# A change to a kernel

A Trainium2 kernel in raw Bass for eight cores. Each change is traced through the code before it is run; then its result is given, and at the end why.

## The inputs

From the reference program:

~~~python
kernel_name = 'mk_dlrm_tower_d1_rec_r8_a5f686'
~~~

The reference program's inputs, by name, type and shape, before any split over the cores:

~~~text
dense_ctx: float32 [512, 16]
ids: int32 [512, 64]
tbl_0: float32 [125000, 16]
tbl_1: float32 [1250, 16]
tbl_2: float32 [12500, 16]
tbl_3: float32 [1000, 16]
tbl_4: float32 [125000, 16]
tbl_5: float32 [1250, 16]
tbl_6: float32 [1000, 16]
tbl_7: float32 [125000, 16]
tbl_8: float32 [12500, 16]
tbl_9: float32 [125000, 16]
tbl_10: float32 [1000, 16]
tbl_11: float32 [12500, 16]
tbl_12: float32 [125000, 16]
tbl_13: float32 [1000, 16]
tbl_14: float32 [1000, 16]
tbl_15: float32 [12500, 16]
tbl_16: float32 [1000, 16]
tbl_17: float32 [125000, 16]
tbl_18: float32 [1250, 16]
tbl_19: float32 [1000, 16]
tbl_20: float32 [125000, 16]
tbl_21: float32 [125000, 16]
tbl_22: float32 [1000, 16]
tbl_23: float32 [1250, 16]
tbl_24: float32 [12500, 16]
tbl_25: float32 [125000, 16]
tbl_26: float32 [1000, 16]
tbl_27: float32 [125000, 16]
tbl_28: float32 [1000, 16]
tbl_29: float32 [125000, 16]
tbl_30: float32 [1250, 16]
tbl_31: float32 [1250, 16]
tbl_32: float32 [1250, 16]
tbl_33: float32 [125000, 16]
tbl_34: float32 [125000, 16]
tbl_35: float32 [125000, 16]
tbl_36: float32 [1000, 16]
tbl_37: float32 [12500, 16]
tbl_38: float32 [12500, 16]
tbl_39: float32 [12500, 16]
tbl_40: float32 [12500, 16]
tbl_41: float32 [1250, 16]
tbl_42: float32 [1250, 16]
tbl_43: float32 [1250, 16]
tbl_44: float32 [1000, 16]
tbl_45: float32 [1250, 16]
tbl_46: float32 [1000, 16]
tbl_47: float32 [1000, 16]
tbl_48: float32 [12500, 16]
tbl_49: float32 [1000, 16]
tbl_50: float32 [1250, 16]
tbl_51: float32 [1000, 16]
tbl_52: float32 [1000, 16]
tbl_53: float32 [1000, 16]
tbl_54: float32 [1250, 16]
tbl_55: float32 [1000, 16]
tbl_56: float32 [12500, 16]
tbl_57: float32 [1250, 16]
tbl_58: float32 [1000, 16]
tbl_59: float32 [12500, 16]
tbl_60: float32 [1250, 16]
tbl_61: float32 [1250, 16]
tbl_62: float32 [12500, 16]
tbl_63: float32 [12500, 16]
W_top1: float32 [400, 512]
b_top1: float32 [512]
W_top2: float32 [512, 256]
b_top2: float32 [256]
W_top3: float32 [256, 1]
L0_rec_W0: float32 [128, 4096]
L0_rec_b0: float32 [128]
L0_rec_W1: float32 [128, 8192]
L0_rec_b1: float32 [128]
L0_rec_W2: float32 [128, 8192]
L0_rec_b2: float32 [128]
~~~

## The kernel

This version passes the check below. Parts that the changes do not touch are left out, as marked.

~~~python
from contextlib import ExitStack
import concourse.bass as bass
from concourse import mybir
ALU = mybir.AluOpType
ACT = mybir.ActivationFunctionType
AX = mybir.AxisListType
F32 = mybir.dt.float32
I32 = mybir.dt.int32
U32 = mybir.dt.uint32
FR = mybir.dt.float32r
P = 128
CORES = 8
BATCH, FIELDS, EMBED, MAPS = 512 // CORES, 64, 16, 128
HID1, HID2 = 512, 256
KH1, KH2 = HID1 // P, HID2 // P
SAMPLES = 16
NBLOCKS = BATCH // SAMPLES
COLS = SAMPLES * EMBED
LOOKUPS = SAMPLES // 2
CHUNKS = 2
NCHUNKS = NBLOCKS * CHUNKS
CHUNK_SAMPLES = P // EMBED
BANK = 512
HT, FT = 16, 8
NI0, NJ = FIELDS // HT, FIELDS // FT
HALF = P // 2
PAIR = "pair"
# ... lines 28 to 32 left out
N_SECOND = sum(i != PAIR for i, _ in L1_TILES)
NGROUPS = len(L1_GROUPS)
RING = 3
GROUP_COLS = 4 * COLS
QUAD = BANK // MAPS
QUADS = FIELDS // QUAD
NQUADS = NCHUNKS * QUADS
BLOCK_QUADS = CHUNKS * QUADS
Z_BANKS = 5
WHOLE_QUADS = QUADS
POOL_QUADS = [1, 3, 6, 8, 11, 13]
POOL_QUADS_AT = {0: [], 1: [7, 10, 13], NCHUNKS - 1: [1, 3, 5, 7, 9]}
SCALED = 3
L1_AT = [[16, 18, 20, 22, 24], [13, 16, 19, 22, 25], [8, 12, 16, 20, 24]]
PRODUCT_AHEAD = 4
X1_AFTER, X0T_AFTER = 2, 4
FINISH_AT, GRAM_AT = 3, (6, 9)
RAW_PIECES, SPLIT_SLICES = 4, 8
SLICE = FIELDS * MAPS // SPLIT_SLICES
class Group:
    def __init__(self, c, x):
        self.c, self.x, self.tiles, self.n = c, x, L1_GROUPS[x], c * NGROUPS + x
        self.buf = self.n % RING
        self.first, self.last = x == 0, x == NGROUPS - 1
GROUPS = [Group(c, x) for c in range(NBLOCKS) for x in range(NGROUPS)]
GROUP_AT = {(g.c - 1) * BLOCK_QUADS + L1_AT[g.c - 1][g.x]: g for g in GROUPS if g.c}
PRODUCT_AT = {at - PRODUCT_AHEAD: g for at, g in GROUP_AT.items()}
X1_AT = {(c - 1) * BLOCK_QUADS + L1_AT[c - 1][-1] + X1_AFTER: c for c in range(1, NBLOCKS)}
X0T_AT = {(c - 1) * BLOCK_QUADS + L1_AT[c - 1][-1] + X0T_AFTER: c for c in range(1, NBLOCKS)}
def chunk_of(n):
    return n // QUADS
def first_field(n):
    return n % QUADS * QUAD
def by_pool(n):
    return n % QUADS in POOL_QUADS_AT.get(chunk_of(n), POOL_QUADS)
def pool_quads(end):
    return sum(by_pool(n) for n in range(end))
def dve_terms(end):
    return QUAD * (end - pool_quads(end))
# ... lines 72 to 78 left out
def taken_at(n):
    return pool_steps(n) + 1
def pool_quad(at):
    return next(n for n in range(NQUADS) if by_pool(n) and pool_quads(n) == at)
SET = 32
SIDE = P // SET
NSETS = BATCH // SET
L3_STEPS = FIELDS // SIDE
PIECES = 4
X0_BANKS = [("h", 0), ("f", 0), ("f", 2), ("f", 4), ("f", 6), ("h", 2)]
X0_ASKED = [3, 4, 5, 6, 6]
WARM_UP = 42
def dlrm_tower(nc, ins, out):
    with ExitStack() as ctx:
        def sb(name, shape, dt=F32):
            return ctx.enter_context(nc.sbuf_tensor(name, shape, dt))
        def ps(name, shape):
            return ctx.enter_context(nc.psum_tensor(name, shape, F32))
        def sem(name):
            return ctx.enter_context(nc.semaphore(name))
        w0 = sb("w0", [P, len(L1_TILES), P])
        w1_high = sb("w1_high", [P, FIELDS * MAPS], FR)
        w1_low = sb("w1_low", [P, FIELDS * MAPS], FR)
        w2 = sb("w2", [P, FIELDS, MAPS])
        w1_raw = w2[:, :, :].rearrange("p f o -> p (f o)")
        consts = sb("consts", [P, P + SET + 2 + 2 + KH2 + CHUNK_SAMPLES])
        ident, fold = consts[:, 0:P], consts[:, P:P + SET]
        pair_mask, bias02 = consts[:, P + SET:P + SET + 2], consts[:, P + SET + 2:P + SET + 4]
        wt3 = consts[:, P + SET + 4:P + SET + 4 + KH2]
        sample_mask = consts[:, P + SET + 4 + KH2:]
        bias1 = sb("bias1", [P, 2, MAPS])
        bias3_sum = sb("bias3_sum", [P, 1])
        ids = sb("ids", [P, NBLOCKS * LOOKUPS + 1], I32)
        table_rows = sb("table_rows", [P, NBLOCKS * LOOKUPS], I32)
        emb = sb("emb", [P, NBLOCKS * LOOKUPS, EMBED])
        x0f = sb("x0f", [P, NJ * COLS])
        x0h = sb("x0h", [P, NI0 * COLS])
        x0t = sb("x0t", [P, 2, CHUNKS, FIELDS])
        x0d = sb("x0d", [P, 2, CHUNKS, 2, FIELDS])
        prod = sb("prod", [P, RING, GROUP_COLS])
        w0_second = prod[:, :, :].rearrange("p r n -> p (r n)")[:, 0:N_SECOND * P].rearrange("p (n o) -> p n o", o=P)
        x1 = sb("x1", [P, COLS])
        x1_high = sb("x1_high", [P, 2, COLS], FR)
        x1_low = sb("x1_low", [P, 2, COLS], FR)
        scaled = sb("scaled", [P, SCALED, BANK])
        sums_dve = sb("sums_dve", [P, 2, 2, MAPS])
        sums_pool = sb("sums_pool", [P, 2, BANK])
        x2t = sb("x2t", [P, NCHUNKS, MAPS])
        gram = sb("gram", [P, FIELDS, BATCH])
        early = gram[:, :, :].rearrange("p f b -> p (f b)")
        sel_h = early[:, 0:2 * NI0 * P]
        sel_f = early[:, 2 * NI0 * P:2 * (NI0 + NJ) * P]
        part3 = sb("part3", [P, NSETS, MAPS])
        sums = sb("sums", [P, 3, BATCH])
        hid1 = sb("hid1", [P, KH1 * BATCH])
        hid2 = sb("hid2", [P, KH2 * BATCH])
        y = sb("y", [1, BATCH])
        dense = sb("dense", [EMBED + 1, BATCH])
# ... lines 137 to 139 left out
        x0h_dram = [nc.dram_tensor(f"x0h_dram{c}", (HT, NI0, COLS), F32, kind="Internal").ap() for c in range(NBLOCKS)]
        x0f_dram = [nc.dram_tensor(f"x0f_dram{c}", (FT, NJ, COLS), F32, kind="Internal").ap() for c in range(NBLOCKS)]
        l1_ps = ps("l1_ps", [P, BANK])
        z_ps = ps("z_ps", [P, Z_BANKS, BANK])
        g_ps = ps("g_ps", [P, 2, BANK])
        x0_ps = [z_ps[:, n, :] for n in range(Z_BANKS)] + [g_ps[:, 0, :]]
        t_ps = g_ps[:, 1, :]
        sum2_ps, hid1_ps = z_ps[:, 3, 0:BATCH], z_ps[:, 4, 0:KH1 * BATCH]
        l3_ps = [l1_ps[:, 0:MAPS], z_ps[:, 0, 0:MAPS]]
        sum3_ps, hid2_ps, y_ps = z_ps[:, 1, 0:BATCH], z_ps[:, 2, 0:KH2 * BATCH], z_ps[0:1, 3, 0:BATCH]
        last_gram_ps = [g_ps[:, 0, 0:P], g_ps[:, 1, 0:P], z_ps[:, 1, 0:P], z_ps[:, 2, 0:P]]
        ids_in, consts_in, bias1_in, rows_ready = sem("ids_in"), sem("consts_in"), sem("bias1_in"), sem("rows_ready")
        w0_in, mlp_in = sem("w0_in"), sem("mlp_in")
        raw_in = [sem(f"raw_in{n}") for n in range(RAW_PIECES)]
        w2_in = [sem(f"w2_in{n}") for n in range(PIECES)]
        w0_folded, w_high_ready, w_low_ready = sem("w0_folded"), sem("w_high_ready"), sem("w_low_ready")
        gathered = [sem(f"gathered{c}") for c in range(NBLOCKS)]
        x0_stored = [sem(f"x0_stored{c}") for c in range(NBLOCKS)]
        x0h_in = [sem(f"x0h_in{half}") for half in range(2)]
        x0f_in = [sem(f"x0f_in{half}") for half in range(2)]
        sel_h_ready, sel_f_ready, x0_spread, x0_copied = sem("sel_h_ready"), sem("sel_f_ready"), sem("x0_spread"), sem("x0_copied")
        x0t_filled, x0t_ready, x0d_ready = sem("x0t_filled"), sem("x0t_ready"), sem("x0d_ready")
        prod_ready, prod_used = sem("prod_ready"), sem("prod_used")
        x1_ready, x1_high_ready, x1_low_ready, sum1_done = sem("x1_ready"), sem("x1_high_ready"), sem("x1_low_ready"), sem("sum1_done")
        quad_done, dve_summed = sem("quad_done"), sem("dve_summed")
        scaled_ready, pool_summed = sem("scaled_ready"), sem("pool_summed")
        chunk_summed, x2_ready = sem("chunk_summed"), sem("x2_ready")
        gram_ps_done, gram_copied, gram_by_dve = sem("gram_ps_done"), sem("gram_copied"), sem("gram_by_dve")
        l3_filled, part3_ready, sum3_filled, sum3_done = sem("l3_filled"), sem("part3_ready"), sem("sum3_filled"), sem("sum3_done")
        sum2_filled, sum2_done = sem("sum2_filled"), sem("sum2_done")
        mlp_filled, mlp_ready, bias_ready, out_written = sem("mlp_filled"), sem("mlp_ready"), sem("bias_ready"), sem("out_written")
        block = ctx.enter_context(nc.Block())
        def lookups(c):
            return slice(c * LOOKUPS, (c + 1) * LOOKUPS)
        def samples(c):
            return slice(c * SAMPLES, (c + 1) * SAMPLES)
        def x0_tiles(n):
            kind, first = X0_BANKS[n]
            return (x0h if kind == "h" else x0f)[:, first * COLS:(first + 2) * COLS]
        def weight_slice(w, n):
            return w[:, n * SLICE:(n + 1) * SLICE]
        def quad_weights(w, n):
            return w[:, first_field(n) * MAPS:(first_field(n) + QUAD) * MAPS]
        def quad_bank(n):
            return z_ps[:, n % Z_BANKS, :]
# ... lines 185 to 187 left out
        def gram_of(k):
            return gram[:, :, k * CHUNK_SAMPLES:(k + 1) * CHUNK_SAMPLES].rearrange("h f (u v a) -> h v u a f", u=2, a=2)
# ... lines 190 to 194 left out
        def _(pool):
            def gather(c, q):
                nc.gpsimd.indirect_dma_start(
                    out=emb[:, q, :], out_offset=None, in_=ins["table"],
                    in_offset=bass.IndirectOffsetOnAxis(ap=table_rows[:, q:q + 1].bitcast(U32), axis=0)
                ).then_inc(gathered[c], 16)
            def weights_low(n):
                pool.wait_ge(w_high_ready, n + 1)
                nc.gpsimd.tensor_tensor(weight_slice(w1_low, n), weight_slice(w1_raw, n), weight_slice(w1_high, n).bitcast(F32),
                                        ALU.subtract).then_inc(w_low_ready, 1)
            pool.wait_ge(rows_ready, 1)
            for q in range(LOOKUPS):
                gather(0, q)
            pool.wait_ge(prod_ready, 1)
            for q in range(LOOKUPS, 2 * LOOKUPS):
                gather(1, q)
            for n in range(SPLIT_SLICES):
                weights_low(n)
            ahead = {QUADS + 2 * q: (2, 2 * LOOKUPS + q) for q in range(LOOKUPS)}
            ahead |= {BLOCK_QUADS + 2 * q: (3, 3 * LOOKUPS + q) for q in range(LOOKUPS)}
            steps = 0
            for n in range(NQUADS):
                if n in ahead:
                    pool.wait_ge(dve_summed, dve_terms(n))
                    gather(*ahead[n])
                k, at = chunk_of(n), pool_quads(n)
                place, last = at - pool_quads(k * QUADS), pool_quads((k + 1) * QUADS) - 1
                if not by_pool(n) or place == 0:
                    continue
                total = sums_pool[:, k % 2, :]
                if place > 1:
                    pool.wait_ge(pool_summed, steps)
                elif k >= 2:
                    pool.wait_ge(x2_ready, k - 1)
                pool.wait_ge(scaled_ready, at + 1)
                nc.gpsimd.tensor_tensor(total, total if place > 1 else scaled[:, (at - 1) % SCALED, :], scaled[:, at % SCALED, :],
                                        ALU.add).then_inc(pool_summed, 1)
                steps += 1
                if at == last:
                    for half in (2 * MAPS, MAPS):
                        pool.wait_ge(pool_summed, steps)
                        nc.gpsimd.tensor_tensor(total[:, 0:half], total[:, 0:half], total[:, half:2 * half], ALU.add).then_inc(pool_summed, 1)
                        steps += 1
        @block.sync
        def _(sp):
            sp.dma_start(ids[:, :], ins["ids"]).then_inc(ids_in, 16)
            sp.dma_start(consts[:, :], ins["consts"]).then_inc(consts_in, 16)
            sp.dma_start(w0[:, :, :], ins["w0_first"]).then_inc(w0_in, 16)
            sp.dma_start(w0_second, ins["w0_second"]).then_inc(w0_in, 16)
            def load_raw(n):
                fields = slice(n * FIELDS // RAW_PIECES, (n + 1) * FIELDS // RAW_PIECES)
                sp.dma_start(w2[:, fields, :], ins["w1"][:, fields, :]).then_inc(raw_in[n], 16)
            def store_x0(c):
                half = COLS // 2
                sp.wait_ge(gathered[c], 16 * LOOKUPS)
                for s in range(2):
                    rows = emb[s * FIELDS:(s + 1) * FIELDS, lookups(c), :].rearrange("f q d -> f (q d)")
                    for to in (x0h_dram[c], x0f_dram[c]):
                        sp.dma_start(to[:, :, s * half:(s + 1) * half].rearrange("r n k -> n r k"), rows).then_inc(x0_stored[c], 16)
            def spread_x0h(c, half):
                tiles, rows = NI0 // 2, x0h_dram[c]
                sp.dma_start(x0h[:, half * tiles * COLS:(half + 1) * tiles * COLS],
                             bass.AP(rows.tensor, rows.offset + half * tiles * COLS, [[NI0 * COLS, HT], [0, FT], [1, tiles * COLS]])
                             ).then_inc(x0h_in[half], 16)
            def spread_x0f(c, half):
                tiles, rows = NJ // 2, x0f_dram[c]
                sp.dma_start(x0f[:, half * tiles * COLS:(half + 1) * tiles * COLS],
                             bass.AP(rows.tensor, rows.offset + half * tiles * COLS, [[0, HT], [NJ * COLS, FT], [1, tiles * COLS]])
                             ).then_inc(x0f_in[half], 16)
            def spread_x0(c):
                sp.wait_ge(prod_ready, c * NGROUPS)
                sp.wait_ge(x0_stored[c], 16 * 4)
                spread_x0h(c, 0)
                spread_x0f(c, 0)
                spread_x0f(c, 1)
                spread_x0h(c, 1)
            load_raw(0)
            sp.dma_start(bias1[:, :, :], ins["bias1"]).then_inc(bias1_in, 16)
            sp.wait_ge(gathered[0], 16 * LOOKUPS)
            for n in range(1, RAW_PIECES):
                load_raw(n)
            store_x0(1)
            spread_x0(1)
            sp.wait_ge(w_low_ready, SPLIT_SLICES)
            sp.wait_ge(quad_done, WHOLE_QUADS)
            for n in range(PIECES):
                fields = slice(n * FIELDS // PIECES, (n + 1) * FIELDS // PIECES)
                sp.dma_start(w2[:, fields, :], ins["w2"][:, fields, :]).then_inc(w2_in[n], 16)
            store_x0(2)
            spread_x0(2)
            store_x0(3)
            spread_x0(3)
            sp.dma_start(dense[:, :], ins["dense"]).then_inc(mlp_in, 16)
            sp.dma_start(bias2[:, :], ins["bias2"]).then_inc(mlp_in, 16)
            sp.wait_ge(prod_ready, NBLOCKS * NGROUPS)
            sp.dma_start(wt1[:, 0:3, :], ins["wt1"].rearrange("(k p) n -> p k n", p=P)).then_inc(mlp_in, 16)
            sp.dma_start(wt1[0:EMBED + 1, 3, :], ins["wt1_dense"]).then_inc(mlp_in, 16)
            sp.dma_start(wt2, ins["wt2"].rearrange("(k p) n -> p k n", p=P)).then_inc(mlp_in, 16)
            sp.wait_ge(mlp_ready, 3)
            sp.dma_start(out.rearrange("b a -> a b"), y[0:1, :]).then_inc(out_written, 16)
            sp.wait_ge(out_written, 16)
        @block.vector
        def _(dve):
            dve.wait_ge(ids_in, 16)
            nc.vector.tensor_tensor(table_rows[:, :], ids[:, 0:NBLOCKS * LOOKUPS],
                                    ids[:, NBLOCKS * LOOKUPS:].to_broadcast([P, NBLOCKS * LOOKUPS]), ALU.add).then_inc(rows_ready, 1)
            dve.wait_ge(consts_in, 16)
            nc.vector.tensor_copy(sel_h.rearrange("p (n r) -> p n r", r=FT), ident.unsqueeze(2).to_broadcast([P, P, FT])).then_inc(sel_h_ready, 1)
            dve.wait_ge(w0_in, 16 * 2)
            n = 0
            for at, (i, j) in enumerate(L1_TILES):
                if i != PAIR:
                    rows = slice(HALF if j == 2 * i else 0, P)
                    nc.vector.tensor_tensor(w0[rows, at, :], w0[rows, at, :], w0_second[rows, n, :], ALU.add).then_inc(w0_folded, 1)
                    n += 1
            x0h_tiles = x0h[:, :].rearrange("p (n k) -> p n k", k=COLS)
            x0f_tiles = x0f[:, :].rearrange("p (n k) -> p n k", k=COLS)
            def to(g, rows, first, count):
                return prod[rows, g.buf, first * COLS:(first + count) * COLS].rearrange("p (n k) -> p n k", k=COLS)
            def product(g):
# ... lines 315 to 332 left out
                for s, (kind, i) in enumerate(g.tiles):
                    if kind == PAIR:
                        for rows, e in ((slice(HALF, P), i), (slice(0, HALF), i + 1)):
                            made = nc.vector.tensor_tensor(prod[rows, g.buf, s * COLS:(s + 1) * COLS], x0h_tiles[HALF:P, e, :],
                                                           x0f_tiles[HALF:P, 2 * e + 1, :], ALU.mult)
                made.then_inc(prod_ready, 1)
            def low_x1(c):
                dve.wait_ge(x1_high_ready, c + 1)
                if c >= 2:
                    dve.wait_ge(quad_done, (c - 1) * BLOCK_QUADS)
                nc.vector.tensor_tensor(x1_low[:, c % 2, :], x1[:, :], x1_high[:, c % 2, :].bitcast(F32), ALU.subtract).then_inc(x1_low_ready, 1)
                nc.vector.tensor_reduce(sums[:, 0, samples(c)], x1[:, :].rearrange("p (b d) -> p b d", d=EMBED), AX.X, ALU.add).then_inc(sum1_done, 1)
            def sum_quad(n):
                k = chunk_of(n)
                first = dve_terms(k * QUADS)
                if n % BLOCK_QUADS == 0:
                    dve.wait_ge(x0t_ready, n // BLOCK_QUADS + 1)
                if n % QUADS == 0 and k >= 2:
                    dve.wait_ge(x2_ready, k - 1)
                dve.wait_ge(quad_done, n + 1)
                for f in range(QUAD):
                    term = dve_terms(n) + f
                    total = sums_dve[:, k % 2, f % 2, :]
                    if term >= first + 2:
                        dve.wait_ge(dve_summed, term - 1)
                    nc.vector.scalar_tensor_tensor(total, quad_bank(n)[:, f * MAPS:(f + 1) * MAPS], scale_of(n, f),
                                                   total if term >= first + 2 else bias1[:, f, :], ALU.mult, ALU.add).then_inc(dve_summed, 1)
            def finish_x2(k):
                dve.wait_ge(dve_summed, all_terms(k))
                both = sums_dve[:, k % 2, 0, :], sums_dve[:, k % 2, 1, :]
                if all_steps(k) == all_steps(k - 1):
                    nc.vector.tensor_tensor(x2t[:, k, :], *both, ALU.add).then_inc(x2_ready, 1)
                    return
                nc.vector.tensor_tensor(both[0], *both, ALU.add).then_inc(chunk_summed, 1)
                dve.wait_ge(pool_summed, all_steps(k))
                dve.wait_ge(chunk_summed, sum(all_steps(e) > all_steps(e - 1) for e in range(k + 1)))
                nc.vector.tensor_tensor(x2t[:, k, :], both[0], sums_pool[:, k % 2, 0:MAPS], ALU.add).then_inc(x2_ready, 1)
            for g in GROUPS[:NGROUPS]:
                product(g)
            low_x1(0)
            dve.wait_ge(bias1_in, 16)
            for n in range(NQUADS):
                if not by_pool(n):
# ... lines 376 to 383 left out
            finish_x2(k)
            dve.wait_ge(gram_ps_done, 2 * k + 1)
            for r in (2, 3):
                nc.vector.tensor_copy(gram_of(k)[:, r % 2, r // 2], last_gram_ps[r].rearrange("h (a f) -> h a f", f=FIELDS)).then_inc(gram_by_dve, 1)
        @block.scalar
        def _(act):
            act.wait_ge(consts_in, 16)
            nc.scalar.activation(sel_f.rearrange("p (n h f) -> p n h f", h=HT, f=FT),
                                 ident.rearrange("p (n f) -> p n f", f=FT).unsqueeze(2).to_broadcast([P, 2 * NJ, HT, FT]),
                                 ACT.Copy).then_inc(sel_f_ready, 1)
            def weights_high(n):
                if n % (SPLIT_SLICES // RAW_PIECES) == 0:
                    act.wait_ge(raw_in[n * RAW_PIECES // SPLIT_SLICES], 16)
                nc.scalar.activation(weight_slice(w1_high, n), weight_slice(w1_raw, n), ACT.Copy).then_inc(w_high_ready, 1)
            def turned_x0(c):
                act.wait_ge(x0t_filled, c + 1)
                if c >= 2:
                    act.wait_ge(dve_summed, dve_terms((c - 1) * BLOCK_QUADS))
                    act.wait_ge(gram_ps_done, 2 * CHUNKS * (c - 1))
                turned = t_ps[:, 0:P].rearrange("p (s f) -> p s f", f=FIELDS)
                nc.scalar.activation(x0t[:, c % 2, :, :], turned, ACT.Copy).then_inc(x0t_ready, 1)
                for a in range(2):
                    made = nc.scalar.mul(x0d[:, c % 2, :, a, :], turned, pair_mask[:, a:a + 1])
                made.then_inc(x0d_ready, 1)
            def store_x1(c):
                act.wait_ge(prod_used, (c + 1) * NGROUPS)
                if c == 1:
                    act.wait_ge(quad_done, WHOLE_QUADS)
                if c:
                    act.wait_ge(x1_low_ready, c)
                    act.wait_ge(sum1_done, c)
                nc.scalar.activation(x1[:, :], l1_ps[:, 0:COLS], ACT.Identity, bias=bias02[:, 0:1]).then_inc(x1_ready, 1)
                act.wait_ge(x1_ready, c + 1)
                if c >= 2:
                    act.wait_ge(quad_done, (c - 1) * BLOCK_QUADS)
                nc.scalar.activation(x1_high[:, c % 2, :], x1[:, :], ACT.Copy).then_inc(x1_high_ready, 1)
            def scale_quad(n):
                at = pool_quads(n)
                if at >= SCALED:
                    old = pool_quad(at - SCALED)
                    act.wait_ge(pool_summed, taken_at(old))
                act.wait_ge(x0t_ready, n // BLOCK_QUADS + 1)
                act.wait_ge(quad_done, n + 1)
                for f in range(QUAD):
                    made = nc.scalar.mul(scaled[:, at % SCALED, f * MAPS:(f + 1) * MAPS], quad_bank(n)[:, f * MAPS:(f + 1) * MAPS], scale_of(n, f))
                made.then_inc(scaled_ready, 1)
            def store_gram(k):
                act.wait_ge(gram_ps_done, 2 * k + 2)
                for b in range(2):
                    nc.scalar.activation(gram_of(k)[:, b], g_ps[:, b, 0:2 * P].rearrange("h (u a f) -> h u a f", u=2, f=FIELDS),
                                         ACT.Copy).then_inc(gram_copied, 1)
            def store_part3(t):
                act.wait_ge(l3_filled, t + 1)
                nc.scalar.activation(part3[:, t, :], l3_ps[t], ACT.Copy).then_inc(part3_ready, 1)
            for n in range(len(X0_BANKS)):
                act.wait_ge(x0_spread, n + 1)
                nc.scalar.activation(x0_tiles(n), x0_ps[n], ACT.Copy).then_inc(x0_copied, 1)
            turned_x0(0)
            nc.scalar.mul(bias3_sum[:, :], bias02[:, 1:2], float(EMBED)).then_inc(bias_ready, 1)
            act.wait_ge(bias_ready, 1)
            for n in range(SPLIT_SLICES // 2):
                weights_high(n)
            store_x1(0)
            for n in range(SPLIT_SLICES // 2, SPLIT_SLICES):
                weights_high(n)
            for n in range(NQUADS):
                if by_pool(n):
                    scale_quad(n)
                if n in X1_AT:
                    store_x1(X1_AT[n])
                if n in X0T_AT:
                    turned_x0(X0T_AT[n])
                if n >= QUADS and n % QUADS == GRAM_AT[1] + 1:
                    store_gram(chunk_of(n) - 1)
            k = NCHUNKS - 1
            act.wait_ge(gram_ps_done, 2 * k + 1)
            for r in (0, 1):
                nc.scalar.activation(gram_of(k)[:, r % 2, r // 2], last_gram_ps[r].rearrange("h (a f) -> h a f", f=FIELDS), ACT.Copy).then_inc(gram_copied, 1)
            act.wait_ge(sum2_filled, 1)
            nc.scalar.activation(sums[:, 1, :], sum2_ps, ACT.Copy).then_inc(sum2_done, 1)
            for t in range(NSETS):
                store_part3(t)
            act.wait_ge(sum3_filled, NSETS)
            nc.scalar.activation(sums[:, 2, :], sum3_ps, ACT.Identity, bias=bias3_sum[:, 0:1]).then_inc(sum3_done, 1)
            act.wait_ge(mlp_filled, 1)
            nc.scalar.activation(hid1[:, :], hid1_ps, ACT.Relu).then_inc(mlp_ready, 1)
            act.wait_ge(mlp_filled, 2)
            nc.scalar.activation(hid2[:, :], hid2_ps, ACT.Relu).then_inc(mlp_ready, 1)
            act.wait_ge(mlp_filled, 3)
            nc.scalar.activation(y[:, :], y_ps, ACT.Copy).then_inc(mlp_ready, 1)
        @block.tensor
        def _(pe):
            def contract(g):
                if g.first and g.c:
                    pe.wait_ge(x1_ready, g.c)
                pe.wait_ge(prod_ready, g.n + 1)
                for s, t in enumerate(g.tiles):
                    mm = nc.tensor.matmul(l1_ps[:, 0:COLS], w0[:, L1_TILES.index(t), :], prod[:, g.buf, s * COLS:(s + 1) * COLS],
                                          start=g.first and s == 0, stop=g.last and s == len(g.tiles) - 1)
                mm.then_inc(prod_used, 1)
            def quad(n):
                c, s = n // BLOCK_QUADS, chunk_of(n) % CHUNKS
                chunk = slice(s * P, (s + 1) * P)
                if n >= Z_BANKS:
                    if by_pool(n - Z_BANKS):
                        pe.wait_ge(scaled_ready, pool_quads(n - Z_BANKS + 1))
                    else:
                        pe.wait_ge(dve_summed, dve_terms(n - Z_BANKS + 1))
                if n < WHOLE_QUADS:
                    pe.wait_ge(x1_ready, 1)
                    pe.wait_ge(raw_in[first_field(n) * RAW_PIECES // FIELDS], 16)
                    nc.tensor.matmul(quad_bank(n), x1[:, chunk], quad_weights(w1_raw, n), start=True, stop=True).then_inc(quad_done, 1)
                    return
                if n < 2 * QUADS:
                    pe.wait_ge(w_low_ready, first_field(n) * SPLIT_SLICES // FIELDS + 1)
                if n % BLOCK_QUADS == 0 or n == WHOLE_QUADS:
                    pe.wait_ge(x1_high_ready, c + 1)
                high, low = x1_high[:, c % 2, chunk], x1_low[:, c % 2, chunk]
                nc.tensor.matmul(quad_bank(n), high, quad_weights(w1_high, n), start=True, stop=False)
                nc.tensor.matmul(quad_bank(n), high, quad_weights(w1_low, n), start=False, stop=False)
                if n % BLOCK_QUADS == 0 or n == WHOLE_QUADS:
                    pe.wait_ge(x1_low_ready, c + 1)
                nc.tensor.matmul(quad_bank(n), low, quad_weights(w1_high, n), start=False, stop=True).then_inc(quad_done, 1)
            def turn_x0(c):
                pe.wait_ge(gathered[c], 16 * LOOKUPS)
                if c:
                    pe.wait_ge(gram_copied, 2 * (CHUNKS * c - 1))
                rows = emb[:, lookups(c), :].rearrange("p q d -> p (q d)")
                nc.tensor.transpose(t_ps[:, 0:P], rows, ident).then_inc(x0t_filled, 1)
            def make_gram(k, rs):
                c, s = k // CHUNKS, k % CHUNKS
                if 0 in rs:
                    pe.wait_ge(x2_ready, k + 1)
                    pe.wait_ge(gram_copied, 2 * k)
                    pe.wait_ge(x0d_ready, min(c + 1 + s, NBLOCKS))
                else:
                    pe.wait_ge(gram_ps_done, 2 * k + 1)
                for r in rs:
                    rows = slice(32 * r, 32 * r + 32)
                    to = g_ps[:, r % 2, r // 2 * P:(r // 2 + 1) * P] if k < NCHUNKS - 1 else last_gram_ps[r]
                    mm = nc.tensor.matmul(to, x2t[rows, k, :], x0d[rows, c % 2, s, :, :].rearrange("p a f -> p (a f)"), start=True, stop=True)
                mm.then_inc(gram_ps_done, 1)
            def sum_x2(k):
                return nc.tensor.matmul(sum2_ps[:, k * CHUNK_SAMPLES:(k + 1) * CHUNK_SAMPLES], x2t[:, k, :], sample_mask, start=True, stop=True,
                                        skip_group_check=True)
            def layer3(t, first, end):
                for e in range(first, end):
                    if t == 0 and e % (L3_STEPS // PIECES) == 0:
                        pe.wait_ge(w2_in[e * PIECES // L3_STEPS], 16)
                    for j in range(SIDE):
                        f = SIDE * e + j
                        mm = nc.tensor.matmul(l3_ps[t][j * SET:(j + 1) * SET, :], gram[:, f, t * SET:(t + 1) * SET], w2[:, f, :],
                                              start=e == 0, stop=e == L3_STEPS - 1)
                if end == L3_STEPS:
                    mm.then_inc(l3_filled, 1)
            def sum_side(t):
                pe.wait_ge(part3_ready, t + 1)
                nc.tensor.matmul(sum3_ps[:, t * SET:(t + 1) * SET], part3[:, t, :], fold, start=True, stop=True,
                                 skip_group_check=True).then_inc(sum3_filled, 1)
            def hidden1(n, stop=False):
                rows, rhs = (P, sums[:, n, :]) if n < 3 else (EMBED + 1, dense[:, :])
                for m in range(KH1):
                    mm = nc.tensor.matmul(hid1_ps[:, m * BATCH:(m + 1) * BATCH], wt1[0:rows, n, m * P:(m + 1) * P], rhs,
                                          start=n == 0 and m == 0, stop=stop, skip_group_check=True)
                if stop:
                    mm.then_inc(mlp_filled, 1)
            def hidden2(n):
                for m in range(KH2):
                    if n is None:
                        weights, rhs = bias2[:, m * P:(m + 1) * P], bias2[:, HID2:]
                    else:
                        weights, rhs = wt2[:, n, m * P:(m + 1) * P], hid1[:, n * BATCH:(n + 1) * BATCH]
                    mm = nc.tensor.matmul(hid2_ps[:, m * BATCH:(m + 1) * BATCH], weights, rhs, start=n is None and m == 0,
                                          stop=n == KH1 - 1, skip_group_check=True)
                if n == KH1 - 1:
                    mm.then_inc(mlp_filled, 1)
            def select_x0():
                pe.wait_ge(sel_h_ready, 1)
                pe.wait_ge(sel_f_ready, 1)
                pe.wait_ge(gathered[0], 16 * LOOKUPS)
                rows = emb[:, 0:LOOKUPS, :].rearrange("p q d -> p (q d)")
                for n, (kind, first) in enumerate(X0_BANKS):
                    for t in range(2):
                        for s in range(2):
                            tiles, at = (sel_h, s * NI0 + first + t) if kind == "h" else (sel_f, s * NJ + first + t)
                            to = x0_ps[n][:, (2 * t + s) * P:(2 * t + s + 1) * P]
                            mm = nc.tensor.matmul(to, tiles[:, at * P:(at + 1) * P], rows, start=True, stop=True)
                    mm.then_inc(x0_spread, 1)
            pe.wait_ge(consts_in, 16)
            for n in range(WARM_UP):
                nc.tensor.matmul(t_ps[:, 0:P], ident, ident, start=True, stop=True)
            select_x0()
            turn_x0(0)
            pe.wait_ge(w0_folded, N_SECOND)
            for g in GROUPS[:NGROUPS]:
                contract(g)
            for n in range(NQUADS):
# ... lines 581 to 583 left out
                    turn_x0(X0T_AT[n])
                if n >= QUADS and n % QUADS in GRAM_AT:
                    make_gram(chunk_of(n) - 1, [(0, 1), (2, 3)][GRAM_AT.index(n % QUADS)])
                quad(n)
            k = NCHUNKS - 1
            pe.wait_ge(gram_copied, 2 * k)
            pe.wait_ge(x0d_ready, NBLOCKS)
            layer3(0, 0, 6)
            pe.wait_ge(scaled_ready, pool_quads(NQUADS))
            pe.wait_ge(dve_summed, dve_terms(NQUADS - 3))
            for e in range(k):
                sum_x2(e)
            make_gram(k, (0, 1, 2, 3))
            sum_x2(k).then_inc(sum2_filled, 1)
            layer3(0, 6, L3_STEPS)
            pe.wait_ge(mlp_in, 16 * 5)
            pe.wait_ge(sum1_done, NBLOCKS)
            hidden1(0)
            hidden1(3)
            pe.wait_ge(gram_copied, 2 * k + 2)
            pe.wait_ge(gram_by_dve, 2)
            layer3(1, 0, L3_STEPS)
            hidden2(None)
            sum_side(0)
            sum_side(1)
            pe.wait_ge(sum2_done, 1)
            hidden1(1)
            pe.wait_ge(sum3_done, 1)
            hidden1(2, stop=True)
            pe.wait_ge(mlp_ready, 1)
# ... lines 614 to 619 left out
def kernel(**inputs):
# ... lines 621 to 633 left out
    consts = [np.eye(P, dtype=np.float32), (np.arange(P)[:, None] % SET == np.arange(SET)).astype(np.float32),
              (np.arange(P)[:, None] // EMBED % 2 == np.arange(2)).astype(np.float32)]
    arrays = {
# ... lines 637 to 640 left out
        "w2": w2.reshape(MAPS, MAPS, FIELDS).transpose(1, 2, 0),
        "bias1": np.broadcast_to(np.stack([a["L0_rec_b1"], np.zeros(MAPS, np.float32)]), (P, 2, MAPS)),
        "consts": np.concatenate(consts + [np.stack([a["L0_rec_b0"], a["L0_rec_b2"]], axis=1),
                                           a["W_top3"].reshape(KH2, P).T,
                                           (np.arange(P)[:, None] // EMBED == np.arange(CHUNK_SAMPLES)).astype(np.float32)], axis=1),
        "wt1": a["W_top1"][0:3 * MAPS], "wt1_dense": np.concatenate([a["W_top1"][3 * MAPS:], a["b_top1"][None]]),
        "wt2": a["W_top2"], "bias2": np.concatenate([a["b_top2"], np.ones(BATCH, np.float32)])[None],
    }
# ... lines 649 to 654 left out
        dense = np.concatenate([a["dense_ctx"][k * BATCH:(k + 1) * BATCH].T, np.ones((1, BATCH), np.float32)])
# ... lines 656 to 658 left out
    aps = {name: nc.dram_tensor(f"in_{name}", x.shape, mybir.dt.from_np(x.dtype), kind="ExternalInput").ap()
           for name, x in cores[0].items()}
    out = nc.dram_tensor("out", (BATCH, 1), F32, kind="ExternalOutput").ap()
# ... lines 662 to 665 left out
~~~

## The check

Each version is built for the chip and then run in the instruction-level simulator with its race detector on. The run must end, and the outputs must be finite and agree with the reference within bounds. A version can fail by a data race, a semaphore race, a deadlock, NaN or inf, wrong values, a read of memory that it has not written, or a refusal by the build. The simulator fills memory that was never written with NaN and refuses most reads of bytes that still belong to an earlier tile.

## Change 1, to the kernel above

~~~diff
--- before.py
+++ after.py
@@ -20,6 +20,7 @@
 CHUNKS = 2
 NCHUNKS = NBLOCKS * CHUNKS
 CHUNK_SAMPLES = P // EMBED
+PAIR_COLS = 2 * (FIELDS + 1)
 BANK = 512
 HT, FT = 16, 8
 NI0, NJ = FIELDS // HT, FIELDS // FT
@@ -40,14 +41,14 @@
 BLOCK_QUADS = CHUNKS * QUADS
 Z_BANKS = 5
 WHOLE_QUADS = QUADS
-POOL_QUADS = [1, 3, 6, 8, 11, 13]
-POOL_QUADS_AT = {0: [], 1: [7, 10, 13], NCHUNKS - 1: [1, 3, 5, 7, 9]}
+POOL_QUADS = [1, 3, 5, 7, 9, 11, 13]
+POOL_QUADS_AT = {0: [], 1: [6, 9, 11, 13], NCHUNKS - 1: [1, 3, 5, 7, 9, 11]}
 SCALED = 3
-L1_AT = [[16, 18, 20, 22, 24], [13, 16, 19, 22, 25], [8, 12, 16, 20, 24]]
-PRODUCT_AHEAD = 4
-X1_AFTER, X0T_AFTER = 2, 4
-FINISH_AT, GRAM_AT = 3, (6, 9)
-RAW_PIECES, SPLIT_SLICES = 4, 8
+L1_AT = [[17, 19, 21, 23, 25], [8, 12, 16, 20, 24], [8, 12, 16, 20, 24]]
+PRODUCT_AHEAD = 3
+X1_AFTER, X0T_AFTER = 2, 5
+FINISH_AT, GRAM_AT = 4, (6, 9)
+RAW_PIECES, SPLIT_SLICES, DVE_SLICES = 4, 8, 2
 SLICE = FIELDS * MAPS // SPLIT_SLICES
 class Group:
     def __init__(self, c, x):
@@ -85,6 +86,7 @@
 NSETS = BATCH // SET
 L3_STEPS = FIELDS // SIDE
 PIECES = 4
+L3_AMONG, HID1_AMONG = {5: (0, 4), 7: (4, 8), 9: (8, 12), 11: (12, 16)}, 14
 X0_BANKS = [("h", 0), ("f", 0), ("f", 2), ("f", 4), ("f", 6), ("h", 2)]
 X0_ASKED = [3, 4, 5, 6, 6]
 WARM_UP = 42
@@ -101,11 +103,10 @@
         w1_low = sb("w1_low", [P, FIELDS * MAPS], FR)
         w2 = sb("w2", [P, FIELDS, MAPS])
         w1_raw = w2[:, :, :].rearrange("p f o -> p (f o)")
-        consts = sb("consts", [P, P + SET + 2 + 2 + KH2 + CHUNK_SAMPLES])
+        consts = sb("consts", [P, P + SET + 2 + 2 + KH2])
         ident, fold = consts[:, 0:P], consts[:, P:P + SET]
         pair_mask, bias02 = consts[:, P + SET:P + SET + 2], consts[:, P + SET + 2:P + SET + 4]
-        wt3 = consts[:, P + SET + 4:P + SET + 4 + KH2]
-        sample_mask = consts[:, P + SET + 4 + KH2:]
+        wt3 = consts[:, P + SET + 4:]
         bias1 = sb("bias1", [P, 2, MAPS])
         bias3_sum = sb("bias3_sum", [P, 1])
         ids = sb("ids", [P, NBLOCKS * LOOKUPS + 1], I32)
@@ -114,7 +115,7 @@
         x0f = sb("x0f", [P, NJ * COLS])
         x0h = sb("x0h", [P, NI0 * COLS])
         x0t = sb("x0t", [P, 2, CHUNKS, FIELDS])
-        x0d = sb("x0d", [P, 2, CHUNKS, 2, FIELDS])
+        x0d = sb("x0d", [P, 2, CHUNKS, 2, FIELDS + 1])
         prod = sb("prod", [P, RING, GROUP_COLS])
         w0_second = prod[:, :, :].rearrange("p r n -> p (r n)")[:, 0:N_SECOND * P].rearrange("p (n o) -> p n o", o=P)
         x1 = sb("x1", [P, COLS])
@@ -124,12 +125,13 @@
         sums_dve = sb("sums_dve", [P, 2, 2, MAPS])
         sums_pool = sb("sums_pool", [P, 2, BANK])
         x2t = sb("x2t", [P, NCHUNKS, MAPS])
-        gram = sb("gram", [P, FIELDS, BATCH])
+        gram = sb("gram", [P, FIELDS + 1, BATCH])
+        sums2 = gram[:, FIELDS, :]
         early = gram[:, :, :].rearrange("p f b -> p (f b)")
         sel_h = early[:, 0:2 * NI0 * P]
         sel_f = early[:, 2 * NI0 * P:2 * (NI0 + NJ) * P]
         part3 = sb("part3", [P, NSETS, MAPS])
-        sums = sb("sums", [P, 3, BATCH])
+        sums = sb("sums", [P, 2, BATCH])
         hid1 = sb("hid1", [P, KH1 * BATCH])
         hid2 = sb("hid2", [P, KH2 * BATCH])
         y = sb("y", [1, BATCH])
@@ -143,11 +145,11 @@
         z_ps = ps("z_ps", [P, Z_BANKS, BANK])
         g_ps = ps("g_ps", [P, 2, BANK])
         x0_ps = [z_ps[:, n, :] for n in range(Z_BANKS)] + [g_ps[:, 0, :]]
-        t_ps = g_ps[:, 1, :]
-        sum2_ps, hid1_ps = z_ps[:, 3, 0:BATCH], z_ps[:, 4, 0:KH1 * BATCH]
+        t_ps = [g_ps[:, 1, 0:P]] + [l1_ps[:, COLS:COLS + P]] * (NBLOCKS - 1)
+        hid1_ps = l1_ps[:, P:P + KH1 * BATCH]
         l3_ps = [l1_ps[:, 0:MAPS], z_ps[:, 0, 0:MAPS]]
         sum3_ps, hid2_ps, y_ps = z_ps[:, 1, 0:BATCH], z_ps[:, 2, 0:KH2 * BATCH], z_ps[0:1, 3, 0:BATCH]
-        last_gram_ps = [g_ps[:, 0, 0:P], g_ps[:, 1, 0:P], z_ps[:, 1, 0:P], z_ps[:, 2, 0:P]]
+        last_gram_ps = [bank[:, 0:PAIR_COLS] for bank in (g_ps[:, 0, :], g_ps[:, 1, :], z_ps[:, 1, :], z_ps[:, 2, :])]
         ids_in, consts_in, bias1_in, rows_ready = sem("ids_in"), sem("consts_in"), sem("bias1_in"), sem("rows_ready")
         w0_in, mlp_in = sem("w0_in"), sem("mlp_in")
         raw_in = [sem(f"raw_in{n}") for n in range(RAW_PIECES)]
@@ -158,6 +160,7 @@
         x0h_in = [sem(f"x0h_in{half}") for half in range(2)]
         x0f_in = [sem(f"x0f_in{half}") for half in range(2)]
         sel_h_ready, sel_f_ready, x0_spread, x0_copied = sem("sel_h_ready"), sem("sel_f_ready"), sem("x0_spread"), sem("x0_copied")
+        ones_ready, w_low_by_dve = sem("ones_ready"), sem("w_low_by_dve")
         x0t_filled, x0t_ready, x0d_ready = sem("x0t_filled"), sem("x0t_ready"), sem("x0d_ready")
         prod_ready, prod_used = sem("prod_ready"), sem("prod_used")
         x1_ready, x1_high_ready, x1_low_ready, sum1_done = sem("x1_ready"), sem("x1_high_ready"), sem("x1_low_ready"), sem("sum1_done")
@@ -166,7 +169,6 @@
         chunk_summed, x2_ready = sem("chunk_summed"), sem("x2_ready")
         gram_ps_done, gram_copied, gram_by_dve = sem("gram_ps_done"), sem("gram_copied"), sem("gram_by_dve")
         l3_filled, part3_ready, sum3_filled, sum3_done = sem("l3_filled"), sem("part3_ready"), sem("sum3_filled"), sem("sum3_done")
-        sum2_filled, sum2_done = sem("sum2_filled"), sem("sum2_done")
         mlp_filled, mlp_ready, bias_ready, out_written = sem("mlp_filled"), sem("mlp_ready"), sem("bias_ready"), sem("out_written")
         block = ctx.enter_context(nc.Block())
         def lookups(c):
@@ -208,9 +210,9 @@
             pool.wait_ge(prod_ready, 1)
             for q in range(LOOKUPS, 2 * LOOKUPS):
                 gather(1, q)
-            for n in range(SPLIT_SLICES):
+            for n in range(DVE_SLICES, SPLIT_SLICES):
                 weights_low(n)
-            ahead = {QUADS + 2 * q: (2, 2 * LOOKUPS + q) for q in range(LOOKUPS)}
+            ahead = {QUADS - 1 + q: (2, 2 * LOOKUPS + q) for q in range(LOOKUPS)}
             ahead |= {BLOCK_QUADS + 2 * q: (3, 3 * LOOKUPS + q) for q in range(LOOKUPS)}
             steps = 0
             for n in range(NQUADS):
@@ -275,13 +277,14 @@
                 load_raw(n)
             store_x0(1)
             spread_x0(1)
-            sp.wait_ge(w_low_ready, SPLIT_SLICES)
+            store_x0(2)
+            spread_x0(2)
+            sp.wait_ge(w_low_by_dve, DVE_SLICES)
+            sp.wait_ge(w_low_ready, SPLIT_SLICES - DVE_SLICES)
             sp.wait_ge(quad_done, WHOLE_QUADS)
             for n in range(PIECES):
                 fields = slice(n * FIELDS // PIECES, (n + 1) * FIELDS // PIECES)
                 sp.dma_start(w2[:, fields, :], ins["w2"][:, fields, :]).then_inc(w2_in[n], 16)
-            store_x0(2)
-            spread_x0(2)
             store_x0(3)
             spread_x0(3)
             sp.dma_start(dense[:, :], ins["dense"]).then_inc(mlp_in, 16)
@@ -300,6 +303,8 @@
                                     ids[:, NBLOCKS * LOOKUPS:].to_broadcast([P, NBLOCKS * LOOKUPS]), ALU.add).then_inc(rows_ready, 1)
             dve.wait_ge(consts_in, 16)
             nc.vector.tensor_copy(sel_h.rearrange("p (n r) -> p n r", r=FT), ident.unsqueeze(2).to_broadcast([P, P, FT])).then_inc(sel_h_ready, 1)
+            nc.vector.tensor_copy(x0d[:, :, :, :, FIELDS].rearrange("p b s a -> p (b s) a"),
+                                  pair_mask.unsqueeze(1).to_broadcast([P, 2 * CHUNKS, 2])).then_inc(ones_ready, 1)
             dve.wait_ge(w0_in, 16 * 2)
             n = 0
             for at, (i, j) in enumerate(L1_TILES):
@@ -340,7 +345,8 @@
                 dve.wait_ge(x1_high_ready, c + 1)
                 if c >= 2:
                     dve.wait_ge(quad_done, (c - 1) * BLOCK_QUADS)
-                nc.vector.tensor_tensor(x1_low[:, c % 2, :], x1[:, :], x1_high[:, c % 2, :].bitcast(F32), ALU.subtract).then_inc(x1_low_ready, 1)
+                nc.vector.scalar_tensor_tensor(x1_low[:, c % 2, :], l1_ps[:, 0:COLS], bias02[:, 0:1], x1_high[:, c % 2, :].bitcast(F32),
+                                               ALU.add, ALU.subtract).then_inc(x1_low_ready, 1)
                 nc.vector.tensor_reduce(sums[:, 0, samples(c)], x1[:, :].rearrange("p (b d) -> p b d", d=EMBED), AX.X, ALU.add).then_inc(sum1_done, 1)
             def sum_quad(n):
                 k = chunk_of(n)
@@ -369,6 +375,10 @@
                 nc.vector.tensor_tensor(x2t[:, k, :], both[0], sums_pool[:, k % 2, 0:MAPS], ALU.add).then_inc(x2_ready, 1)
             for g in GROUPS[:NGROUPS]:
                 product(g)
+            for n in range(DVE_SLICES):
+                dve.wait_ge(w_high_ready, n + 1)
+                nc.vector.tensor_tensor(weight_slice(w1_low, n), weight_slice(w1_raw, n), weight_slice(w1_high, n).bitcast(F32),
+                                        ALU.subtract).then_inc(w_low_by_dve, 1)
             low_x1(0)
             dve.wait_ge(bias1_in, 16)
             for n in range(NQUADS):
@@ -384,7 +394,7 @@
             finish_x2(k)
             dve.wait_ge(gram_ps_done, 2 * k + 1)
             for r in (2, 3):
-                nc.vector.tensor_copy(gram_of(k)[:, r % 2, r // 2], last_gram_ps[r].rearrange("h (a f) -> h a f", f=FIELDS)).then_inc(gram_by_dve, 1)
+                nc.vector.tensor_copy(gram_of(k)[:, r % 2, r // 2], last_gram_ps[r].rearrange("h (a f) -> h a f", a=2)).then_inc(gram_by_dve, 1)
         @block.scalar
         def _(act):
             act.wait_ge(consts_in, 16)
@@ -400,10 +410,10 @@
                 if c >= 2:
                     act.wait_ge(dve_summed, dve_terms((c - 1) * BLOCK_QUADS))
                     act.wait_ge(gram_ps_done, 2 * CHUNKS * (c - 1))
-                turned = t_ps[:, 0:P].rearrange("p (s f) -> p s f", f=FIELDS)
+                turned = t_ps[c].rearrange("p (s f) -> p s f", f=FIELDS)
                 nc.scalar.activation(x0t[:, c % 2, :, :], turned, ACT.Copy).then_inc(x0t_ready, 1)
                 for a in range(2):
-                    made = nc.scalar.mul(x0d[:, c % 2, :, a, :], turned, pair_mask[:, a:a + 1])
+                    made = nc.scalar.mul(x0d[:, c % 2, :, a, 0:FIELDS], turned, pair_mask[:, a:a + 1])
                 made.then_inc(x0d_ready, 1)
             def store_x1(c):
                 act.wait_ge(prod_used, (c + 1) * NGROUPS)
@@ -430,7 +440,7 @@
             def store_gram(k):
                 act.wait_ge(gram_ps_done, 2 * k + 2)
                 for b in range(2):
-                    nc.scalar.activation(gram_of(k)[:, b], g_ps[:, b, 0:2 * P].rearrange("h (u a f) -> h u a f", u=2, f=FIELDS),
+                    nc.scalar.activation(gram_of(k)[:, b], g_ps[:, b, 0:2 * PAIR_COLS].rearrange("h (u a f) -> h u a f", u=2, a=2),
                                          ACT.Copy).then_inc(gram_copied, 1)
             def store_part3(t):
                 act.wait_ge(l3_filled, t + 1)
@@ -447,24 +457,23 @@
             for n in range(SPLIT_SLICES // 2, SPLIT_SLICES):
                 weights_high(n)
             for n in range(NQUADS):
-                if by_pool(n):
-                    scale_quad(n)
+                if n >= QUADS and n % QUADS == GRAM_AT[1] + 1:
+                    store_gram(chunk_of(n) - 1)
                 if n in X1_AT:
                     store_x1(X1_AT[n])
                 if n in X0T_AT:
                     turned_x0(X0T_AT[n])
-                if n >= QUADS and n % QUADS == GRAM_AT[1] + 1:
-                    store_gram(chunk_of(n) - 1)
+                if by_pool(n):
+                    scale_quad(n)
+                if n == NQUADS - QUADS + HID1_AMONG - 1:
+                    store_part3(0)
             k = NCHUNKS - 1
             act.wait_ge(gram_ps_done, 2 * k + 1)
             for r in (0, 1):
-                nc.scalar.activation(gram_of(k)[:, r % 2, r // 2], last_gram_ps[r].rearrange("h (a f) -> h a f", f=FIELDS), ACT.Copy).then_inc(gram_copied, 1)
-            act.wait_ge(sum2_filled, 1)
-            nc.scalar.activation(sums[:, 1, :], sum2_ps, ACT.Copy).then_inc(sum2_done, 1)
-            for t in range(NSETS):
-                store_part3(t)
+                nc.scalar.activation(gram_of(k)[:, r % 2, r // 2], last_gram_ps[r].rearrange("h (a f) -> h a f", a=2), ACT.Copy).then_inc(gram_copied, 1)
+            store_part3(1)
             act.wait_ge(sum3_filled, NSETS)
-            nc.scalar.activation(sums[:, 2, :], sum3_ps, ACT.Identity, bias=bias3_sum[:, 0:1]).then_inc(sum3_done, 1)
+            nc.scalar.activation(sums[:, 1, :], sum3_ps, ACT.Identity, bias=bias3_sum[:, 0:1]).then_inc(sum3_done, 1)
             act.wait_ge(mlp_filled, 1)
             nc.scalar.activation(hid1[:, :], hid1_ps, ACT.Relu).then_inc(mlp_ready, 1)
             act.wait_ge(mlp_filled, 2)
@@ -475,7 +484,8 @@
         def _(pe):
             def contract(g):
                 if g.first and g.c:
-                    pe.wait_ge(x1_ready, g.c)
+                    pe.wait_ge(x0d_ready, g.c)
+                    pe.wait_ge(x1_low_ready, g.c)
                 pe.wait_ge(prod_ready, g.n + 1)
                 for s, t in enumerate(g.tiles):
                     mm = nc.tensor.matmul(l1_ps[:, 0:COLS], w0[:, L1_TILES.index(t), :], prod[:, g.buf, s * COLS:(s + 1) * COLS],
@@ -495,7 +505,11 @@
                     nc.tensor.matmul(quad_bank(n), x1[:, chunk], quad_weights(w1_raw, n), start=True, stop=True).then_inc(quad_done, 1)
                     return
                 if n < 2 * QUADS:
-                    pe.wait_ge(w_low_ready, first_field(n) * SPLIT_SLICES // FIELDS + 1)
+                    at = first_field(n) * SPLIT_SLICES // FIELDS
+                    if at < DVE_SLICES:
+                        pe.wait_ge(w_low_by_dve, at + 1)
+                    else:
+                        pe.wait_ge(w_low_ready, at - DVE_SLICES + 1)
                 if n % BLOCK_QUADS == 0 or n == WHOLE_QUADS:
                     pe.wait_ge(x1_high_ready, c + 1)
                 high, low = x1_high[:, c % 2, chunk], x1_low[:, c % 2, chunk]
@@ -507,25 +521,23 @@
             def turn_x0(c):
                 pe.wait_ge(gathered[c], 16 * LOOKUPS)
                 if c:
-                    pe.wait_ge(gram_copied, 2 * (CHUNKS * c - 1))
+                    pe.wait_ge(x1_low_ready, c + 1)
                 rows = emb[:, lookups(c), :].rearrange("p q d -> p (q d)")
-                nc.tensor.transpose(t_ps[:, 0:P], rows, ident).then_inc(x0t_filled, 1)
+                nc.tensor.transpose(t_ps[c], rows, ident).then_inc(x0t_filled, 1)
             def make_gram(k, rs):
                 c, s = k // CHUNKS, k % CHUNKS
                 if 0 in rs:
                     pe.wait_ge(x2_ready, k + 1)
                     pe.wait_ge(gram_copied, 2 * k)
-                    pe.wait_ge(x0d_ready, min(c + 1 + s, NBLOCKS))
+                    pe.wait_ge(x0d_ready, c + 1)
+                    pe.wait_ge(ones_ready, 1)
                 else:
                     pe.wait_ge(gram_ps_done, 2 * k + 1)
                 for r in rs:
                     rows = slice(32 * r, 32 * r + 32)
-                    to = g_ps[:, r % 2, r // 2 * P:(r // 2 + 1) * P] if k < NCHUNKS - 1 else last_gram_ps[r]
+                    to = g_ps[:, r % 2, r // 2 * PAIR_COLS:(r // 2 + 1) * PAIR_COLS] if k < NCHUNKS - 1 else last_gram_ps[r]
                     mm = nc.tensor.matmul(to, x2t[rows, k, :], x0d[rows, c % 2, s, :, :].rearrange("p a f -> p (a f)"), start=True, stop=True)
                 mm.then_inc(gram_ps_done, 1)
-            def sum_x2(k):
-                return nc.tensor.matmul(sum2_ps[:, k * CHUNK_SAMPLES:(k + 1) * CHUNK_SAMPLES], x2t[:, k, :], sample_mask, start=True, stop=True,
-                                        skip_group_check=True)
             def layer3(t, first, end):
                 for e in range(first, end):
                     if t == 0 and e % (L3_STEPS // PIECES) == 0:
@@ -541,7 +553,7 @@
                 nc.tensor.matmul(sum3_ps[:, t * SET:(t + 1) * SET], part3[:, t, :], fold, start=True, stop=True,
                                  skip_group_check=True).then_inc(sum3_filled, 1)
             def hidden1(n, stop=False):
-                rows, rhs = (P, sums[:, n, :]) if n < 3 else (EMBED + 1, dense[:, :])
+                rows, rhs = [(P, sums[:, 0, :]), (P, sums2), (P, sums[:, 1, :]), (EMBED + 1, dense[:, :])][n]
                 for m in range(KH1):
                     mm = nc.tensor.matmul(hid1_ps[:, m * BATCH:(m + 1) * BATCH], wt1[0:rows, n, m * P:(m + 1) * P], rhs,
                                           start=n == 0 and m == 0, stop=stop, skip_group_check=True)
@@ -571,7 +583,7 @@
                     mm.then_inc(x0_spread, 1)
             pe.wait_ge(consts_in, 16)
             for n in range(WARM_UP):
-                nc.tensor.matmul(t_ps[:, 0:P], ident, ident, start=True, stop=True)
+                nc.tensor.matmul(g_ps[:, 1, 0:P], ident, ident, start=True, stop=True)
             select_x0()
             turn_x0(0)
             pe.wait_ge(w0_folded, N_SECOND)
@@ -584,29 +596,26 @@
                     turn_x0(X0T_AT[n])
                 if n >= QUADS and n % QUADS in GRAM_AT:
                     make_gram(chunk_of(n) - 1, [(0, 1), (2, 3)][GRAM_AT.index(n % QUADS)])
+                if n >= NQUADS - QUADS and n % QUADS in L3_AMONG:
+                    pe.wait_ge(gram_copied, 2 * CHUNKS * (NBLOCKS // 2))
+                    pe.wait_ge(x0d_ready, NBLOCKS)
+                    layer3(0, *L3_AMONG[n % QUADS])
+                if n == NQUADS - QUADS + HID1_AMONG:
+                    pe.wait_ge(part3_ready, 1)
+                    pe.wait_ge(mlp_in, 16 * 5)
+                    pe.wait_ge(sum1_done, NBLOCKS)
+                    hidden1(0)
+                    hidden1(3)
                 quad(n)
             k = NCHUNKS - 1
-            pe.wait_ge(gram_copied, 2 * k)
-            pe.wait_ge(x0d_ready, NBLOCKS)
-            layer3(0, 0, 6)
             pe.wait_ge(scaled_ready, pool_quads(NQUADS))
-            pe.wait_ge(dve_summed, dve_terms(NQUADS - 3))
-            for e in range(k):
-                sum_x2(e)
             make_gram(k, (0, 1, 2, 3))
-            sum_x2(k).then_inc(sum2_filled, 1)
-            layer3(0, 6, L3_STEPS)
-            pe.wait_ge(mlp_in, 16 * 5)
-            pe.wait_ge(sum1_done, NBLOCKS)
-            hidden1(0)
-            hidden1(3)
             pe.wait_ge(gram_copied, 2 * k + 2)
             pe.wait_ge(gram_by_dve, 2)
             layer3(1, 0, L3_STEPS)
             hidden2(None)
             sum_side(0)
             sum_side(1)
-            pe.wait_ge(sum2_done, 1)
             hidden1(1)
             pe.wait_ge(sum3_done, 1)
             hidden1(2, stop=True)
@@ -641,8 +650,7 @@
         "w2": w2.reshape(MAPS, MAPS, FIELDS).transpose(1, 2, 0),
         "bias1": np.broadcast_to(np.stack([a["L0_rec_b1"], np.zeros(MAPS, np.float32)]), (P, 2, MAPS)),
         "consts": np.concatenate(consts + [np.stack([a["L0_rec_b0"], a["L0_rec_b2"]], axis=1),
-                                           a["W_top3"].reshape(KH2, P).T,
-                                           (np.arange(P)[:, None] // EMBED == np.arange(CHUNK_SAMPLES)).astype(np.float32)], axis=1),
+                                           a["W_top3"].reshape(KH2, P).T], axis=1),
         "wt1": a["W_top1"][0:3 * MAPS], "wt1_dense": np.concatenate([a["W_top1"][3 * MAPS:], a["b_top1"][None]]),
         "wt2": a["W_top2"], "bias2": np.concatenate([a["b_top2"], np.ones(BATCH, np.float32)])[None],
     }
~~~

### Trace

1. The diff in order.
- Constants: `PAIR_COLS` = 130; new pool quad lists; `L1_AT`, `PRODUCT_AHEAD` 3, `X0T_AFTER` 5, `FINISH_AT` 4, `DVE_SLICES` 2, `L3_AMONG`, `HID1_AMONG` 14.
- SBUF: `consts` loses `sample_mask`; `x0d` gets a 65th column; `gram` a 65th row, `sums2`; `sums` shrinks to 2.
- PSUM: `t_ps` is a list, entry 0 in `g_ps` bank 1, the others `l1_ps[:, 256:384]`; `hid1_ps` is `l1_ps[:, 128:384]`; `last_gram_ps` is 130 wide.
- Semaphores: `ones_ready` and `w_low_by_dve` in, the `sum2` pair out.
- Pool: low slices 2..7; block-2 gathers at n = 15..22.
- SP: block-2 store and spread come before the `w2` load.
- DVE: mask column write, two low slices, `low_x1` from PSUM.
- ACT: loop order, `store_part3(0)` at n = 125.
- PE: new waits, layer 3 and the start of hidden layer 1 among the last quads.
- Host: `consts` array narrowed.

2. Does SBUF grow? Per partition: `gram` +64·4 = 256, `x0d` +8·4 = 32, `consts` −8·4 = 32, `sums` −64·4 = 256. Net zero. The host array drops the same 8 columns, and `wt3 = consts[:, P + SET + 4:]` is the remaining KH2 = 2.

3. Does column 64 give the x2 sums? `pair_mask[p, a]` is 1 where p//16%2 == a. In 32 rows starting at 32r, the product with `x2t` sums the 16 embedding rows of sample a. The copy target is `h v u a f` with f = 65, so the value reaches `gram[:, 64, sample]`. The source, 260 columns split with u=2, a=2, also gives f = 65. The bank holds 512, so columns 130..259 fit. `hidden1` maps n=1 to `sums2`, n=2 to `sums[:, 1, :]`, which ACT now writes. The values agree.

4. Who writes column 64 before PE reads it? DVE, over `[P, (b s), a]`: the strides 260 and 130 merge. `make_gram` waits `ones_ready` 1. ACT writes only `0:FIELDS`, so the elements are disjoint and column 64 survives each refill.

5. Is the `l1_ps` bank kept to one engine at a time? Block 1: contracts at PE n = 17..25. ACT's `store_x1(1)` at 27 waits `prod_used`, reads PSUM, then increments `x1_ready`, `x1_high_ready`. DVE's `low_x1(1)` waits `x1_high_ready` 2 and then reads PSUM. PE's `turn_x0(1)` at 30 waits `x1_low_ready` 2. ACT's `turned_x0(1)` waits `x0t_filled` 2. The first contract of block 2, n = 40, waits `x0d_ready` 2 and `x1_low_ready` 2. The last block has its transpose at 93; `layer3` starts at 117 behind `x0d_ready` 4, which follows `x0t_filled` 4 and so `x1_low_ready` 4. The Trainium skill's PSUM page says two engines in one bank and quadrant collide even for reads; these waits separate every pair.

6. Is `low_x1` legal and right? Its inputs are one PSUM tensor, a pointer scalar and `x1_high`; both SBUF inputs start at partition 0. It computes (l1 + bias) − high, what `x1 − high` was. The bank still holds l1, by step 5.

7. The gram wait fell from `min(c + 1 + s, NBLOCKS)` to `c + 1`. Does anything in `g_ps[1]` lose its guard? Of the transposes only `t_ps[0]` lies there, and `x0d_ready` 1 covers its reader. Refills of `x0d` for c = 2 wait `gram_ps_done` 4, meaning grams 0 and 1 are made; c = 3 waits 8.

8. Layer 3 early: `gram_copied` 8 means four chunks copied, samples 0..31, which set 0 reads. Steps (0,4)…(12,16) cover L3_STEPS = 16 at n = 117, 119, 121, 123, and `w2_in` is waited at e = 0, 4, 8, 12. Does another start clear the open group's bits in `l1_ps`? Quads use `z_ps`, grams `g_ps`; the last transpose was at 93. No. `l3_filled` 1 is met at PE 123, ACT reads at 125, and PE at 126 waits `part3_ready` 1 before `hidden1(0)` starts in that bank. Its one start clears the bank's bits; the other three column ranges then overwrite, and the following terms add. Layer 3 set 1 is in z bank 0, so the partial sum stays.

9. Low slices: PE in chunk 1 needs slice (n%16)//2. Slices 0, 1 wait `w_low_by_dve` 1, 2; slice 2 waits `w_low_ready` 1; slice 7 waits 6. Pool increments six times. SP waits 2 and 6 and `quad_done` 16 before overwriting the raw weights. All readers of `w1_raw` are covered.

10. Can the new orders lock? Block-1 products fall at DVE 14, 16, 18, 20, 22. The product at 20 reuses a buffer contracted at PE 17; assuming ring waits, in the unseen `product`, that is earlier. SP's `spread_x0(2)` waits `prod_ready` 10, at DVE 22; its data is needed at 37. `spread_x0(3)` waits 15, at DVE 53, needed at 69. PE 30 waits on `low_x1(1)`; its call is unseen, and at DVE 27 it would need only ACT 27. ACT 30 takes `turned_x0` before `scale_quad(30)`, matching PE's transpose before its quad. `finish_x2` at index 4, if called at `FINISH_AT`, precedes the gram at 6. `store_gram` at 10 waits for PE index 9. No cycle.

11. Pool ring: chunk 1 has quads 22, 25, 27, 29. ACT's fourth scale, n = 29, waits until 22 is taken, by Pool's step at 25. Pool's gather at 22 waits DVE terms below 22, available. Seven-quad chunks reuse a slot six quads later. `pool_steps` is left out; its callers are generic in the list lengths, the new 4, 6, 7. Keys 15..22 and 32..46 do not overlap.

12. End banks: quads 125, 126, 127 use z 0, 1, 2 and are DVE's; `x2_ready` 8 follows their reads, before the last gram writes z 1, 2. Quad 123 (z 3) is ACT's, covered by `scaled_ready`. Sum 3, hidden 2 and layer 3 set 1 follow `gram_copied` 16 and `gram_by_dve` 2; copies total 14 + 2. The removed `sum2` waits guarded only removed buffers. DVE and ACT interleave elements of `gram`, disjointly.

13. Weighing: no fault was found. The riskiest new access is the transpose and the DVE read sharing the `l1_ps` bank, closed by `pe.wait_ge(x1_low_ready, c + 1)` and `pe.wait_ge(x0d_ready, g.c)`. The remaining doubt is the unseen placement of `low_x1` and `pool_steps`. The forecast is a pass.

Verdict before the run: it passes the check (chance of passing: 86 in 100).

### Result

The version passed the check. It also gave the right result on a Trainium2 chip.

## Why change 1 passed

A near version deadlocked:

~~~text
DeadlockException: Deadlock detected!
simulate(): machine quiescent with 21 timeline(s) still parked — deadlock:
  core 0 I-1366: parked on SemWait { wait: SyncWait { sync_type: semaphore, id: 144, ant_name: Some("quad_done"), wait_mode: sem_ge_imm, wait_value: Some(30), wait_reg: None }, receive_overhead_ns: 8 }
  core 0 I-153: parked on SemWait { wait: SyncWait { sync_type: semaphore, id: 146, ant_name: Some("scaled_ready"), wait_mode: sem_ge_imm, wait_value: Some(4), wait_reg: None }, receive_overhead_ns: 35 }
[cut]
~~~

From that version to this one:

~~~diff
--- before.py
+++ after.py
@@ -506,5 +506,9 @@
                     return
                 if n < 2 * QUADS:
-                    pe.wait_ge(w_low_ready, first_field(n) * SPLIT_SLICES // FIELDS + 1)
+                    at = first_field(n) * SPLIT_SLICES // FIELDS
+                    if at < DVE_SLICES:
+                        pe.wait_ge(w_low_by_dve, at + 1)
+                    else:
+                        pe.wait_ge(w_low_ready, at - DVE_SLICES + 1)
                 if n % BLOCK_QUADS == 0 or n == WHOLE_QUADS:
                     pe.wait_ge(x1_high_ready, c + 1)
~~~

The change splits the low-weight work. Pool now runs `for n in range(DVE_SLICES, SPLIT_SLICES)`, so `w_low_ready` ends at 8 − 2 = 6, and Vector raises `w_low_by_dve` to 2. The easiest break is PE's wait before each quad of chunk 1.

The near version kept the threshold `first_field(n) * SPLIT_SLICES // FIELDS + 1`. At n = 28, `first_field` is 48, so the wait is for 48·8/64 + 1 = 7, which six increments never reach. PE stops before quad 28 and `quad_done` stays at 28. The message fits: the wait for `quad_done` 30 is the one `scale_quad(29)` makes, likely ACT's. `scaled_ready` 4 is Pool's wait for that same quad, the fourth of 22, 25, 27, 29. PE's own wait is not in the lines printed, so its place is derived from the code.

In the version that passed, `at < DVE_SLICES` sends slices 0 and 1 to `w_low_by_dve` 1 and 2. Slices 2 to 7 wait `at - DVE_SLICES + 1`, which is 1 to 6, the exact total. The branch also makes PE wait for the engine that wrote each slice. The old wait for 1 would have meant that slice 2 was done, not slice 0; the message names no race for that. The rule comes from the code: a threshold above a semaphore's final count never passes.

The trace in hindsight. Step 9 decided it, by matching slices 0, 1 and 2 to 7 with totals 2 and 6. Two statements elsewhere are false.

Step 10: "ACT 30 takes `turned_x0` before `scale_quad(30)`". Quad 30 has index 14, absent from `[6, 9, 11, 13]`, so it has no scale. The two meet at n = 61 and 93, both index 13.

Step 11: "Seven-quad chunks reuse a slot six quads later". That holds inside a chunk; over a boundary it is eight, for example 41 to 49.

Neither changes the outcome. Step 10 rested on the unseen `product` ring waits and on the unseen calls of `low_x1` and `finish_x2`, and step 11 on the unseen `pool_steps`. The pass settles those doubts for the simulator, and the chip run gave the right result.

To carry over. When a loop's slices are divided between two engines with a semaphore each, recompute every consumer's threshold against each semaphore's final count, at the first slice, at the split and at the last slice, and check that each wait names the engine that wrote the slice.
